# A change to a kernel

A Trainium2 kernel in raw Bass. Each change is traced through the code before it is run; then its result is given, and at the end why.

## The inputs

The reference program's inputs, by name, type and shape:

~~~text
x: float32 [8, 512, 256]
ctx_512: float32 [8, 1601, 128]
L0_attn_Wq: float32 [256, 16, 64]
L0_attn_Wkv_down: float32 [256, 64]
L0_attn_Wk_up: float32 [64, 16, 64]
L0_attn_Wv_up: float32 [64, 16, 64]
L0_attn_Wout: float32 [16, 64, 256]
L0_xattn_Wk: float32 [256, 256]
L0_xattn_bk: float32 [256]
L0_xattn_Wq: float32 [256, 256]
L0_xattn_bq: float32 [256]
L0_xattn_Wv: float32 [256, 256]
L0_xattn_bv: float32 [256]
L0_xattn_Wck: float32 [128, 256]
L0_xattn_bck: float32 [256]
L0_xattn_Wcq: float32 [256, 256]
L0_xattn_bcq: float32 [256]
L0_xattn_Wcv: float32 [128, 256]
L0_xattn_bcv: float32 [256]
L0_xattn_Wp: float32 [256, 256]
L0_xattn_bp: float32 [256]
L0_ffn_router_w: float32 [8, 256]
L0_ffn_router_b: float32 [8]
L0_ffn_experts_inter: float32 [7, 256, 1024]
L0_ffn_experts_out: float32 [7, 1024, 256]
~~~

## The kernel

This version passes the check below. Parts that the changes do not touch are left out, as marked.

~~~python
from contextlib import ExitStack
import concourse.bass as bass
from concourse import mybir
F32 = mybir.dt.float32
F32R = mybir.dt.float32r
BF16 = mybir.dt.bfloat16
I32 = mybir.dt.int32
U32 = mybir.dt.uint32
ALU = mybir.AluOpType
ACT = mybir.ActivationFunctionType
AX = mybir.AxisListType
P = 128
B, S, D = 8, 512, 256
DC = D // P
TT = S // P
H0, HD, LD = 16, 64, 64
PAIRS = H0 // 2
H1, HW = 16, 16
QUADS = H1 // 4
SC, CW = 1601, 128
SCP = SC + 1
CT = -(-SC // P)
LAST = SC - (CT - 1) * P
CH = TT + CT
NE, NX, FI = 8, 7, 1024
FC = FI // P
CAP = (B * S) // NE
SLOTS = NX * CAP
ROW = D + 4
FAR = 65536
WEIGHT_SLOTS = 2
MASKED = -1e30
EPS = 1e-5
RSQRT_SEED = 0x5F3759DF
# ... lines 35 to 38 left out
    def sb(self, name, shape, dt):
        return self.ctx.enter_context(self.nc.sbuf_tensor(name, shape, dt))
    def ps(self, name, shape, dt=F32):
        return self.ctx.enter_context(self.nc.psum_tensor(name, shape, dt))
    def sem(self, name):
        return self.ctx.enter_context(self.nc.semaphore(name))
class Chain:
    def __init__(self, engine, sem, first, passed=None):
        self.engine, self.sem, self.first, self.n, self.passed = engine, sem, first, 0, passed
    def link(self, ins, apart=False):
        self.n += 1
        ins.then_inc(self.sem, 1)
        self.engine.wait_ge(self.sem, self.first + self.n)
        if apart:
            self.engine.sem_inc(self.passed, 1)
def at_least(engine, sem, value):
    if not isinstance(value, int) or value > 0:
        engine.wait_ge(sem, value)
def wait_apart(engine, passed, sem, value):
    engine.wait_ge(sem, value)
    engine.sem_inc(passed, 1)
# ... lines 60 to 63 left out
def slotted_steps(engine, count, slots, body):
    for n in range(slots):
        body(n, n, slots)
    with engine.Fori(1, count // slots - 1) as m:
        for k in range(slots):
            body(m * slots + k, k, slots)
    for k in range(slots):
        body(count - slots + k, k, slots - 1 - k)
LN_LINKS = 14
def norm_stats(nc, chain, x, w):
    link = chain.link
    for t in range(TT):
        last = nc.vector.bn_stats(w["stats"][:, t, :], x[:, t, :])
    link(last, apart=True)
    for t in range(TT):
        last = nc.vector.bn_aggr(w["mv"][:, t, :], w["stats"][:, t, :])
    link(last)
def norm_root(nc, chain, w):
    link = chain.link
    var, y, a = w["var"][:, :], w["rstd"][:, :], w["newton"][:, :]
    link(nc.vector.tensor_scalar_add(var, w["mv"][:, :, 1], EPS))
    link(nc.vector.tensor_scalar(a.bitcast(I32), var.bitcast(I32), 1, None, ALU.logical_shift_right))
    link(nc.vector.tensor_scalar(y.bitcast(I32), a.bitcast(I32), -1.0, float(RSQRT_SEED), ALU.mult, ALU.add))
    for _ in range(3):
        link(nc.vector.scalar_tensor_tensor(out=a, in0=y, scalar=-0.5, in1=y, op0=ALU.mult, op1=ALU.mult))
        link(nc.vector.tensor_tensor(a, a, var, ALU.mult))
        link(nc.vector.scalar_tensor_tensor(out=y, in0=a, scalar=1.5, in1=y, op0=ALU.add, op1=ALU.mult))
def norm_apply(nc, x, xn, w):
    for t in range(TT):
        last = nc.vector.tensor_scalar(xn[:, t, :], x[:, t, :], w["mv"][:, t, 0:1], w["rstd"][:, t:t + 1],
                                       ALU.subtract, ALU.mult)
    return last
def layer_norm(nc, chain, x, xn, w, xn_free=None):
    n0 = chain.n
    norm_stats(nc, chain, x, w)
    norm_root(nc, chain, w)
    assert chain.n - n0 == LN_LINKS
    if xn_free:
        at_least(chain.engine, *xn_free)
    return norm_apply(nc, x, xn, w)
def ln_work(r, tag):
    return {"stats": r.sb(f"stats_{tag}", [P, TT, 6], F32), "mv": r.sb(f"mv_{tag}", [P, TT, 2], F32),
            "var": r.sb(f"var_{tag}", [P, TT], F32), "rstd": r.sb(f"rstd_{tag}", [P, TT], F32),
            "newton": r.sb(f"newton_{tag}", [P, TT], F32)}
# ... lines 108 to 111 left out
def transpose_tokens(nc, xn, ident, pT):
    for d in range(DC):
        for t in range(TT):
            last = nc.tensor.transpose(pT[:, d, t * P:(t + 1) * P], xn[:, t, d * P:(d + 1) * P], ident[:, :])
    return last
# ... lines 117 to 126 left out
        rw = r.sb("p_rw", [NE, D], F32)
# ... lines 128 to 212 left out
            nc.vector.tensor_copy(g["rwT"][:, :, :], pB[:, 2, 0:DC * NE].rearrange("p (c e) -> p c e", c=DC)).then_inc(rw_done, 1)
# ... lines 214 to 242 left out
                    last = nc.tensor.transpose(pB[:, n, q * LD:(q + 1) * LD], w[:, q * P:(q + 1) * P], g["ident"][0:LD, 0:LD])
# ... lines 244 to 246 left out
                last = nc.tensor.transpose(pB[:, 2, c * NE:(c + 1) * NE], rw[:, c * P:(c + 1) * P], g["ident"][0:NE, 0:NE])
# ... lines 248 to 268 left out
        K = 2
# ... lines 270 to 277 left out
        pT = r.ps("a_pT", [P, DC, S])
        pL = r.ps("a_pL", [P, S])
        pV = r.ps("a_pV", [P, TT, LD])
        pQ = r.ps("a_pQ", [P, 4, S])
        x_in, chain_s, xn_ready, tr_done, x_high, x_low = (r.sem(n) for n in (
            "a_x_in", "a_chain", "a_xn_ready", "a_tr_done", "a_x_high", "a_x_low"))
        lat_done, v_done, q_done, high, low, v_ready = (r.sem(n) for n in ("a_lat_done", "a_v_done", "a_q_done", "a_high", "a_low", "a_v_ready"))
        lat_out, passed = r.sem("a_lat_out"), r.sem("a_passed")
# ... lines 286 to 297 left out
            def batch(b, k, follow):
                wait_apart(sp, passed, low, b * JOBS + 1)
                wait_apart(sp, passed, v_ready, b + 1)
                sp.dma_start(g["lat_h"][b], lh[:, :].bitcast(F32)).then_inc(lat_out, 16)
                sp.dma_start(g["lat_l"][b], ll[:, :].bitcast(F32)).then_inc(lat_out, 16)
                sp.dma_start(g["lat_v"][b], v[:, :, :]).then_inc(lat_out, 16)
                for half in range(2):
                    wait_apart(sp, passed, low, b * JOBS + 1 + (half + 1) * HALF)
                    mine = slice(half * HALF, (half + 1) * HALF)
                    for src, dst in ((qh, g["q0h"]), (ql, g["q0l"])):
                        sp.dma_start(dst[bass.ds(b * PAIRS + half * HALF, HALF)].rearrange("q p n -> p q n"),
                                     src[:, mine, :].bitcast(F32)).then_inc(q_out[half], 16)
                    if half == 0 and follow >= 2:
                        wait_apart(sp, passed, xn_ready, b + 2)
                        load_x(b + 2)
# ... lines 313 to 336 left out
            def batch(b, k, follow):
                chain = Chain(dve, chain_s, (b + 1) * LN_LINKS, passed)
                at_least(dve, lat_out, b * 48)
                dve.wait_ge(high, b * JOBS + 1)
                nc.vector.tensor_tensor(ll[:, :], pL[0:LD, :], lh[0:LD, :].bitcast(F32), ALU.subtract).then_inc(low, 1)
                for q in range(PAIRS):
                    if q in NORM_AT and follow:
                        norm_part(b + 1, chain, NORM_AT.index(q))
                    if q == TURN_AT and follow:
                        split_x(b + 1, 1 - k)
                    if q % HALF == 0:
                        at_least(dve, q_out[q // HALF], b * 32)
                    dve.wait_ge(high, b * JOBS + q + 2)
                    nc.vector.tensor_tensor(ql[:, q, :], pQ[:, q % 4, :], qh[:, q, :].bitcast(F32), ALU.subtract).then_inc(low, 1)
# ... lines 351 to 358 left out
            def batch(b, k, follow):
                at_least(act, lat_out, b * 48)
                act.wait_ge(lat_done, b + 1)
                nc.scalar.activation(lh[:, :], pL[:, :], ACT.Copy).then_inc(high, 1)
                act.wait_ge(v_done, b + 1)
                nc.scalar.activation(v[:, :, :], pV[:, :, :], ACT.Copy).then_inc(v_ready, 1)
                for q in range(PAIRS):
                    if q == TURN_AT and follow:
                        turned(b + 1, 1 - k)
                    if q % HALF == 0:
                        at_least(act, q_out[q // HALF], b * 32)
                    act.wait_ge(q_done, b * PAIRS + q + 1)
                    nc.scalar.activation(qh[:, q, :], pQ[:, q % 4, :], ACT.Copy).then_inc(high, 1)
# ... lines 372 to 379 left out
            def batch(b, k, follow):
                pe.wait_ge(x_low, b * DC + DC)
                at_least(pe, low, b * JOBS - JOBS + 1)
                for d in range(DC):
                    last = three_passes(nc, pL[:, :], (g["ddh"][:, d, :, :], g["ddl"][:, d, :, :]), (xh[k][:, d, :], xl[k][:, d, :]),
                                        d == 0, d == DC - 1)
                last.then_inc(lat_done, 1)
                at_least(pe, v_ready, b)
                for t in range(TT):
                    for d in range(DC):
                        toks = slice(t * P, (t + 1) * P)
                        last = three_passes(nc, pV[:, t, :], (xh[k][:, d, toks], xl[k][:, d, toks]),
                                            (g["ddh"][:, d, 0, :], g["ddl"][:, d, 0, :]), d == 0, d == DC - 1)
                last.then_inc(v_done, 1)
                for q in range(PAIRS):
                    if q == TURN_AT and follow:
                        turn(b + 1)
                    at_least(pe, low, b * JOBS + q - 2 if q >= 4 else b * JOBS + q - 3)
                    for d in range(DC):
                        cols = slice(q * P, (q + 1) * P)
                        last = three_passes(nc, pQ[:, q % 4, :], (g["wth"][:, d, cols], g["wtl"][:, d, cols]),
                                            (xh[k][:, d, :], xl[k][:, d, :]), d == 0, d == DC - 1)
                    last.then_inc(q_done, 1)
            slotted_steps(pe, B, K, batch)
def latent_attention(nc, g):
    with ExitStack() as ctx:
        r = Resources(nc, ctx)
        K = 4
# ... lines 408 to 421 left out
        FAR = 3.0e38
# ... lines 423 to 427 left out
        KZ = 2
        q_in = [r.sem(f"b_q_in_{k}") for k in range(K)]
        row_in = [r.sem(f"b_row_in_{k}") for k in range(2)]
        stored = [r.sem(f"b_stored_{k}") for k in range(KZ)]
# ... lines 432 to 438 left out
        PIECES = 4
        ADDS = TT - 1
        MAXIMA = [("both", t) for t in range(2)] + [("one", t, h) for t in range(2, TT) for h in range(2)]
        TURN = ("turn",)
# ... lines 443 to 569 left out
            def store(it, k):
                act.wait_ge(z_ready, it + 1)
                act.dma_start(g["z0"][it], z[k % KZ][:, :]).then_inc(stored[k % KZ], 16)
# ... lines 573 to 608 left out
                    nc.tensor.transpose(pM[0:2 * TT, slot, 0:P], negm[k][:, :], g["ident"][:, :]).then_inc(job_done, 1)
# ... lines 610 to 667 left out
def cross_stage(nc, g, i):
    with ExitStack() as ctx:
# ... lines 670 to 673 left out
        xnT = r.sb("c_xnT", [P, DC, S], F32)
# ... lines 675 to 682 left out
        pO = r.ps("c_pO", [P, TT, D])
        pT = r.ps("c_pT", [P, DC, S])
        pJ = r.ps("c_pJ", [P, 4, 512])
        z_in, x_in, c_in, chain_s, ones_set = (r.sem(n) for n in ("c_z_in", "c_x_in", "c_c_in", "c_chain", "c_ones_set"))
        o_done, xn_ready, tr_done, xnT_ready = (r.sem(n) for n in ("c_o_done", "c_xn_ready", "c_tr_done", "c_xnT_ready"))
        job_done, high, low, vals, ctr = (r.sem(n) for n in ("c_job_done", "c_high", "c_low", "c_vals", "c_ctr"))
        keys_out, cvals_out, vals_out, passed = (r.sem(n) for n in ("c_keys_out", "c_cvals_out", "c_vals_out", "c_passed"))
# ... lines 690 to 761 left out
        def _(pool):
            nc.gpsimd.memset(vx[:, :, :, HW:2 * HW], 1.0).then_inc(ones_set, 1)
        @block.scalar
        def _(act):
            def batch(b):
                for n, job in enumerate(jobs):
# ... lines 768 to 777 left out
                    if job[0] in ("key", "split"):
# ... lines 779 to 783 left out
                        if job[0] == "key":
                            lo, wd = NCOL[job[2]]
                            dst, src, bias = ch[:, job[1], lo:lo + wd], pJ[:, n % 4, 0:wd], g["bias_col"][:, 3, job[1]:job[1] + 1]
                        else:
                            dst, src, bias = sh[:, job[1], job[2], :], pJ[:, n % 4, :], g["bias_col"][:, job[1], job[2]:job[2] + 1]
# ... lines 789 to 791 left out
        def _(dve):
            dve.wait_ge(ones_set, 1)
            def batch(b):
                chain = Chain(dve, chain_s, b * (LN_LINKS + 1), passed)
# ... lines 796 to 811 left out
                for n, job in enumerate(jobs):
                    if n in NORM_AT:
                        norm_part(NORM_AT.index(n))
                    if job[0] in ("key", "split"):
                        at_least(dve, high, b * NSPL + count("split", n + 1))
                        if job[0] == "key":
                            lo, wd = NCOL[job[2]]
                            dst, hi_, src, bias = (cl[:, job[1], lo:lo + wd], ch[:, job[1], lo:lo + wd], pJ[:, n % 4, 0:wd],
                                                   g["bias_col"][:, 3, job[1]:job[1] + 1])
                        else:
                            dst, hi_, src, bias = (sl[:, job[1], job[2], :], sh[:, job[1], job[2], :], pJ[:, n % 4, :],
# ... lines 823 to 825 left out
                    if job[0] in ("cval", "val"):
# ... lines 827 to 830 left out
                        for a in range(2):
# ... lines 832 to 834 left out
                            rows = LAST if job[0] == "cval" and tile == CT - 1 else P
# ... lines 836 to 842 left out
        def _(pe):
            def batch(b):
                for n, job in enumerate(jobs):
# ... lines 846 to 852 left out
                    if job[0] == "ctx":
                        for q in range(4):
                            t = job[1] * 4 + q
                            if t < CT:
                                rows = P if t < CT - 1 else LAST
                                last = nc.tensor.transpose(slot[:, q * P:q * P + rows], c[0:rows, t, :], g["ident"][0:rows, 0:rows])
# ... lines 859 to 872 left out
                    if job[0] == "cval":
                        for a in range(2):
                            t = 2 * job[1] + a
                            if t < CT:
                                rows = P if t < CT - 1 else LAST
# ... lines 878 to 886 left out
                    if job[0] == "split":
                        wt = g[("xWq", "xWk", "xWcq")[job[1]]]
# ... lines 889 to 900 left out
def mixed_attention(nc, g):
    with ExitStack() as ctx:
        r = Resources(nc, ctx)
        K = 3
# ... lines 905 to 910 left out
        part = [r.sb(f"d_part_{k}", [P, 4 * TT, 4], F32) for k in range(K)]
# ... lines 912 to 919 left out
        RISES, FAR = 4, 3.0e38
# ... lines 921 to 927 left out
        in_self, in_cross, in_v, self_row, cross_row, stored = (
# ... lines 929 to 954 left out
        before, between, after = {}, {}, {}
        first, last_of = {}, {}
        FAMILY = {"both": "self", "leap": "cross", "tail": "cross"}
        def add(job, at):
# ... lines 959 to 973 left out
        for it in range(STEPS):
# ... lines 975 to 997 left out
        def _(sp):
# ... lines 999 to 1043 left out
        def _(pool):
# ... lines 1045 to 1065 left out
        def _(dve):
# ... lines 1067 to 1138 left out
        def _(act):
            def copy_sums(it, cross):
# ... lines 1141 to 1143 left out
                nc.scalar.activation(y[:, cross, :], pY[:, :], ACT.Copy).then_inc(y_ready, 1)
            def positive_part(number):
                x = rises[number]
                act.wait_ge(job_done, number + 1)
                if x >= RISES:
                    (_, t, j, a), at = jobs[rise_jobs[x - RISES]]
                    act.wait_ge(job_read, reads[place[("leap", t, j, a), at]] + 1)
                nc.scalar.activation(rise[:, x % RISES, :], pM[:, number % RING, :], ACT.Relu).then_inc(risen, 1)
            for it in range(STEPS):
                for c in range(CH):
                    _, _, lo, n = chunk(c)
                    for j in range(2):
                        act.wait_ge(st_done, (it * CH + c) * 2 + j + 1)
                        nc.scalar.activation(prob[0:n, prob_slot(it, c), 2 * j:2 * j + 2, lo:S], pS[0:n, j, :, lo:S], ACT.Exp,
                                             scale=HW ** -0.5).then_inc(exp_done, 1)
# ... lines 1159 to 1168 left out
        def _(pe):
            def half(a, rows):
                return slice(a * 64, a * 64 + rows)
            def make(number):
# ... lines 1173 to 1178 left out
                if kind == "both":
# ... lines 1180 to 1210 left out
                elif kind == "turn" and job[1] == 0:
                    pe.wait_ge(job_read, reads[last_of["self", at]] + 1)
                    nc.tensor.transpose(pM[0:SELF, slot, 0:P], negm[k][:, 0:SELF], g["ident"][:, :]).then_inc(job_done, 1)
                elif kind == "turn":
                    pe.wait_ge(comb, at + 1)
                    nc.tensor.transpose(pM[0:SELF, slot, 0:P], negm[k][:, SELF:2 * SELF], g["ident"][:, :]).then_inc(job_done, 1)
                else:
                    cross = job[1]
                    pe.wait_ge(y_ready, 2 * at + cross + 1)
                    for t in range(TT):
                        last = nc.tensor.transpose(pM[:, slot, t * P:(t + 1) * P], y[:, cross, t * P:(t + 1) * P], g["ident"][:, :])
# ... lines 1222 to 1253 left out
                for c in range(CH):
                    scores(it, c, 0)
                    for number in before[it, c]:
                        make(number)
                    scores(it, c, 1)
                    for number in between[it, c]:
                        make(number)
                    if c > 0:
                        values(it, c - 1)
                    elif it > 0:
                        values(it - 1, CH - 1)
                    for number in after[it, c]:
                        make(number)
            values(STEPS - 1, CH - 1)
            for number in closing:
                make(number)
# ... lines 1270 to 1485 stand in the diff
def expert_stage(nc, g, i):
    with ExitStack() as ctx:
        r = Resources(nc, ctx)
        K = WEIGHT_SLOTS
        CTT = CAP // P
        wi, wo, weights_in = g["wi"], g["wo"], g["weights_in"]
        rows = [r.sb(f"f_rows_{k}", [P, CTT, ROW], F32) for k in range(K)]
        y = [r.sb(f"f_y_{k}", [P, CTT, D], F32) for k in range(K)]
        wih, wil = (r.sb(f"f_{n}", [P, DC, FI], F32R) for n in ("wih", "wil"))
        woh, wol = (r.sb(f"f_{n}", [P, FC, D], F32R) for n in ("woh", "wol"))
        xh, xl = (r.sb(f"f_{n}", [P, DC, CAP], F32R) for n in ("xh", "xl"))
        hh, hl = (r.sb(f"f_{n}", [P, FC, CAP], F32R) for n in ("hh", "hl"))
        pT = r.ps("f_pT", [P, DC, CAP])
        pH = r.ps("f_pH", [P, 4, CAP])
        pO = r.ps("f_pO", [P, CTT, D])
        rows_in = [r.sem(f"f_rows_in_{k}") for k in range(K)]
        wi_high, wi_low, wo_high, wo_low, x_high, x_low, h_high, h_low = (r.sem(f"f_{n}") for n in (
            "wi_high", "wi_low", "wo_high", "wo_low", "x_high", "x_low", "h_high", "h_low"))
        tr_done, h_done, o_done, y_ready, added = (r.sem(n) for n in ("f_tr_done", "f_h_done", "f_o_done", "f_y_ready", "f_added"))
        passed = r.sem("f_passed")
        block = ctx.enter_context(nc.Block())
        SPLIT_WO = 2
        def experts(engine, body):
            for k in range(K):
                body(k, k, True)
            with engine.Fori(1, NX // K) as m:
                for k in range(K):
                    body(m * K + k, k, True)
            body(NX - 1, 0, False)
        @block.sync
        def _(sp):
            def load_rows(e, k):
                sp.dma_start(rows[k][:, :, :], g["slot_rows"][bass.ds(e * CAP, CAP)].rearrange("(t p) c -> p t c", p=P)).then_inc(rows_in[k], 16)
            def body(e, k):
                wait_apart(sp, passed, wo_low, e - K + 1)
                load_weights(sp, g, i, e, k)
                wait_apart(sp, passed, added, (e - K + 1) * 16 * CTT)
# ... lines 1523 to 1525 left out
            with sp.Fori(1, NX // K) as m:
                for k in range(K):
                    body(m * K + k, k)
            body(NX - 1, 0)
            sp.wait_ge(added, NX * 16 * CTT)
        @block.tensor
        def _(pe):
            def turn(e, k):
                pe.wait_ge(rows_in[k], (e // K) * 16 + 16)
                at_least(pe, x_low, e * DC)
                for d in range(DC):
                    for t in range(CTT):
                        last = nc.tensor.transpose(pT[:, d, t * P:(t + 1) * P], rows[k][:, t, d * P:(d + 1) * P], g["ident"][:, :])
                last.then_inc(tr_done, 1)
            turn(0, 0)
            def body(e, k, follow):
                pe.wait_ge(wi_low, e + 1)
                pe.wait_ge(x_low, e * DC + DC)
                for f in range(FC):
                    at_least(pe, h_low, e * FC + f - 3)
                    for d in range(DC):
                        cols = slice(f * P, (f + 1) * P)
# ... lines 1548 to 1553 left out
                for t in range(CTT):
                    if t == CTT - 1 and follow:
                        turn(e + 1, 1 - k)
                    for f in range(FC):
                        toks = slice(t * P, (t + 1) * P)
                        last = three_passes(nc, pO[:, t, :], (hh[:, f, toks], hl[:, f, toks]), (woh[:, f, :], wol[:, f, :]),
                                            f == 0, f == FC - 1)
                last.then_inc(o_done, 1)
            experts(pe, body)
        @block.scalar
        def _(act):
            def split_wi(e, k):
                act.wait_ge(weights_in[k], (e // K) * 32 + 32)
                at_least(act, h_done, e * FC)
                nc.scalar.activation(wih[:, :, :], wi[k][:, :, :], ACT.Copy).then_inc(wi_high, 1)
            def split_x(e):
                act.wait_ge(tr_done, e + 1)
                for d in range(DC):
                    nc.scalar.activation(xh[:, d, :], pT[:, d, :], ACT.Copy).then_inc(x_high, 1)
            split_wi(0, 0)
            split_x(0)
            def body(e, k, follow):
                for f in range(FC):
                    if f == SPLIT_WO:
                        at_least(act, o_done, e)
                        nc.scalar.activation(woh[:, :, :], wo[k][:, :, :], ACT.Copy).then_inc(wo_high, 1)
                    act.wait_ge(h_done, e * FC + f + 1)
                    if f == 0:
                        at_least(act, o_done, e)
# ... lines 1583 to 1588 left out
        def _(dve):
            def split_wi(e, k):
                dve.wait_ge(wi_high, e + 1)
                nc.vector.tensor_tensor(wil[:, :, :], wi[k][:, :, :], wih[:, :, :].bitcast(F32), ALU.subtract).then_inc(wi_low, 1)
            def split_x(e):
                for d in range(DC):
                    dve.wait_ge(x_high, e * DC + d + 1)
                    nc.vector.tensor_tensor(xl[:, d, :], pT[:, d, :], xh[:, d, :].bitcast(F32), ALU.subtract).then_inc(x_low, 1)
            split_wi(0, 0)
            split_x(0)
            def body(e, k, follow):
                for f in range(FC):
                    if f == SPLIT_WO:
                        dve.wait_ge(wo_high, e + 1)
                        nc.vector.tensor_tensor(wol[:, :, :], wo[k][:, :, :], woh[:, :, :].bitcast(F32), ALU.subtract).then_inc(wo_low, 1)
                    dve.wait_ge(h_high, e * FC + f + 1)
                    nc.vector.scalar_tensor_tensor(out=hl[:, f, :], in0=pH[:, f % 4, :], scalar=0.0, in1=hh[:, f, :].bitcast(F32),
                                                   op0=ALU.max, op1=ALU.subtract).then_inc(h_low, 1)
# ... lines 1607 to 1609 left out
                dve.wait_ge(o_done, e + 1)
# ... lines 1611 to 1616 left out
        def _(pool):
            def body(e, k, follow):
                pool.wait_ge(y_ready, e + 1)
                at_least(pool, added, e * 16 * CTT)
                pool.sem_inc(passed, 1)
                for t in range(CTT):
                    pool.indirect_dma_start(
                        out=i["out"].rearrange("b s d -> (b s) d"),
                        out_offset=bass.IndirectOffsetOnAxis(ap=rows[k][:, t, D + 1:D + 2].bitcast(U32), axis=0),
                        in_=y[k][:, t, :], in_offset=None, bounds_check=B * S - 1, oob_is_err=False,
                        compute_op=ALU.add).then_inc(added, 16)
# ... lines 1628 to 1642 left out
            "ident": r.sb("ident", [P, P], F32), "identb": r.sb("identb", [P, P], BF16),
# ... lines 1644 to 1646 left out
            "before": r.sb("before", [P, P], BF16), "onesb": r.sb("onesb", [P, P], BF16), "ones": r.sb("ones", [P, P], F32),
            "tok": r.sb("tok", [P, TT], I32), "slot0": r.sb("slot0", [P, TT, NE], I32), "prio": r.sb("prio", [P, TT, NE], I32),
            "bias_col": r.sb("bias_col", [P, 4, DC], F32), "bias_row": r.sb("bias_row", [P, 3, D], F32),
            "router_bias": r.sb("router_bias", [P, NE], F32), "rwT": r.sb("rwT", [P, DC, NE], F32),
            "wp": r.sb("wp", [P, DC, D], F32),
            "x_res": r.sb("x_res", [P, B * TT * D], F32),
# ... lines 1653 to 1697 left out
~~~

## The check

Each version is built for the chip and then run in the instruction-level simulator with its race detector on. The run must end, and the outputs must be finite and agree with the reference within bounds. A version can fail by a data race, a semaphore race, a deadlock, NaN or inf, wrong values, a read of memory that it has not written, or a refusal by the build. The simulator fills memory that was never written with NaN and refuses most reads of bytes that still belong to an earlier tile. The race detector takes semaphore waits and drains, with what follows from them, as order. Queue order serves between TensorE's matmuls and transposes, except in the row-tile case below; on another engine it does not order a compute instruction's write after an earlier compute instruction's read, whatever the distance. It also counts as data races, when nothing orders them, two engines on one PSUM bank and 32-partition quadrant, reads included; two matmuls from different row tiles of one tiling mode into one bank and quadrant; and two Pool instructions in which different Q7 cores both read or both write the same 16 partitions, the cores being counted from each operand's start partition. A wait on an engine's compute instruction covers its earlier compute instructions. Most reads of SBUF or PSUM bytes last written under another tensor's name are refused, padding included.

## Change 1, to the kernel above

~~~diff
--- before.py
+++ after.py
@@ -1270,216 +1270,296 @@
 def route_stage(nc, g, i):
     with ExitStack() as ctx:
         r = Resources(nc, ctx)
-        K = 2
-        z = [r.sb(f"e_z_{k}", [P, TT, D], F32) for k in range(K)]
-        zT = r.sb("e_zT", [P, DC, S], F32)
-        x = [r.sb(f"e_x_{k}", [P, TT, D], F32) for k in range(K)]
-        rows = [r.sb(f"e_rows_{k}", [P, 2, TT, ROW], F32) for k in range(K)]
+        GROUPS = ((0,), (1, 2), (3, 4), (5, 6), (7,))
+        NG, GB = len(GROUPS), 2
+        GT = GB * TT
+        KZ, KT, KR, KX = 3, 2, 3, 2
+        z = [r.sb(f"e_z_{k}", [P, TT, D], F32) for k in range(KZ)]
+        zT = [r.sb(f"e_zT_{k}", [P, DC, S], F32) for k in range(KT)]
+        x = [r.sb(f"e_x_{k}", [P, GT, D], F32) for k in range(KX)]
+        rows = [r.sb(f"e_rows_{k}", [P, 2, GT, ROW], F32) for k in range(KR)]
         xnT = r.sb("e_xnT", [P, DC, S], F32)
-        o = r.sb("e_o", [P, TT, D], F32)
-        w = ln_work(r, "e")
-        def small(name, dt=F32, shape=(P, TT, NE)):
+        stats, mv = r.sb("e_stats", [P, GT, 6], F32), r.sb("e_mv", [P, GT, 2], F32)
+        var, rstd, newton = (r.sb(f"e_{n}", [P, GT], F32) for n in ("var", "rstd", "newton"))
+        def small(name, dt=F32, shape=(P, GT, NE)):
             return r.sb(f"e_{name}", list(shape), dt)
         lg, wt, rest, eq, s1, s2, gt, both, where, pick = (small(n) for n in (
             "lg", "wt", "rest", "eq", "s1", "s2", "gt", "both", "where", "pick"))
         mask = small("mask", BF16)
-        run = small("run", BF16, (P, TT + 1, NE))
-        top, tot, noop = (small(n, F32, (P, TT)) for n in ("top", "tot", "noop"))
-        idx = [small(f"idx_{k}", I32, (P, 2, TT)) for k in range(K)]
-        pO = r.ps("e_pO", [P, TT, D])
+        run = small("run", BF16, (P, GT + 1, NE))
+        top, tot, noop = (small(n, F32, (P, GT)) for n in ("top", "tot", "noop"))
+        idx = [small(f"idx_{k}", I32, (P, 2, GT)) for k in range(KR)]
+        pO = [r.ps(f"e_pO_{k}", [P, TT, D]) for k in range(KT)]
         pT = r.ps("e_pT", [P, DC, S])
-        pZ = r.ps("e_pZ", [P, DC, S])
-        pL = r.ps("e_pL", [P, TT, NE])
-        pC = r.ps("e_pC", [P, TT, NE])
-        z_in = [r.sem(f"e_z_in_{k}") for k in range(K)]
-        front_chain, back_chain, pad_set, o_done, xn_ready, tr_done, xnT_ready = (r.sem(n) for n in (
-            "e_front_chain", "e_back_chain", "e_pad_set", "e_o_done", "e_xn_ready", "e_tr_done", "e_xnT_ready"))
-        lg_done, lg_ready, ex_ready, mask_ready, pos_done, copied, sent_ready, o_ready, sent, stored = (r.sem(n) for n in (
-            "e_lg_done", "e_lg_ready", "e_ex_ready", "e_mask_ready", "e_pos_done", "e_copied", "e_sent_ready", "e_o_ready",
-            "e_sent", "e_stored"))
-        zt_done, zT_ready, passed = r.sem("e_zt_done"), r.sem("e_zT_ready"), r.sem("e_passed")
+        pL = r.ps("e_pL", [P, GT, NE])
+        pC = r.ps("e_pC", [P, GT, NE])
+        z_in = [r.sem(f"e_z_in_{k}") for k in range(KZ)]
+        chain_sem, turned, taken, o_done, x_ready, xn_ready = (r.sem(n) for n in (
+            "e_chain", "e_turned", "e_taken", "e_o_done", "e_x_ready", "e_xn_ready"))
+        lg_done, lg_ready, ex_ready, mask_ready, pos_done, copied, sent_ready, out_ready = (r.sem(n) for n in (
+            "e_lg_done", "e_lg_ready", "e_ex_ready", "e_mask_ready", "e_pos_done", "e_copied", "e_sent_ready", "e_out_ready"))
+        sent = [r.sem(f"e_sent_{k}") for k in range(KR)]
+        stored = r.sem("e_stored")
+        passed = r.sem("e_passed")
         block = ctx.enter_context(nc.Block())
-        FRONT_LINKS, BACK_LINKS = LN_LINKS + 1, 36
-        def over_tiles(a):
-            return a.unsqueeze(2).broadcast_to([P, TT, NE])
+        def tiles(b):
+            for batches_of in GROUPS:
+                if b in batches_of:
+                    j = batches_of.index(b)
+                    return slice(j * TT, (j + 1) * TT)
+        def group_of(b):
+            return next(n for n in range(NG) if b in GROUPS[n])
+        def through(n):
+            return GROUPS[n][-1] + 1 if n >= 0 else 0
+        def batches_of_buffer(n, slots):
+            return sum(len(GROUPS[m]) for m in range(n % slots, n + 1, slots)) if n >= 0 else 0
+        uses = [("z", 0)] + [("z", b + 1) for b in GROUPS[0]]
+        for n in range(NG):
+            if n + 1 < NG:
+                uses += [("z", b + 1) for b in GROUPS[n + 1] if b + 1 < B]
+            uses += [("n", b) for b in GROUPS[n]]
+        use = {key: n for n, key in enumerate(uses)}
         @block.sync
         def _(sp):
-            def load(b, k):
+            def load(b):
                 for q in range(QUADS):
-                    sp.dma_start(z[k][:, :, q * 4 * HW:(q + 1) * 4 * HW],
-                                 g["z1"][b * QUADS + q].rearrange("p (t n) -> p t n", t=TT)).then_inc(z_in[k], 16)
-            for k in range(K):
-                load(k, k)
+                    sp.dma_start(z[b % KZ][:, :, q * 4 * HW:(q + 1) * 4 * HW],
+                                 g["z1"][b * QUADS + q].rearrange("p (t n) -> p t n", t=TT)).then_inc(z_in[b % KZ], 16)
+            def reload(b):
+                wait_apart(sp, passed, turned, use["z", b - KZ] + 1)
+                load(b)
+            def store(n):
+                wait_apart(sp, passed, out_ready, n + 1)
+                at_least(sp, stored, through(n - 1) * 16)
+                for b in GROUPS[n]:
+                    sp.dma_start(i["out"][b].rearrange("(t p) d -> p t d", p=P), x[n % KX][:, tiles(b), :]).then_inc(stored, 16)
+            for b in range(KZ):
+                load(b)
             for k in range(WEIGHT_SLOTS):
                 load_weights(sp, g, i, k, k)
-            def batch(b, k, follow):
-                if follow >= 2:
-                    wait_apart(sp, passed, zt_done, b + 1)
-                    load(b + 2, k)
-                wait_apart(sp, passed, o_ready, b + 1)
-                sp.dma_start(i["out"][b].rearrange("(t p) d -> p t d", p=P), o[:, :, :]).then_inc(stored, 16)
-            slotted_steps(sp, B, K, batch)
+            reload(3)
+            reload(4)
+            reload(5)
+            store(0)
+            reload(6)
+            store(1)
+            reload(7)
+            for n in range(2, NG):
+                store(n)
             sp.wait_ge(stored, B * 16)
         @block.scalar
         def _(act):
             def copy_z(b):
-                act.wait_ge(zt_done, b + 1)
-                at_least(act, o_done, b)
+                act.wait_ge(turned, use["z", b] + 1)
+                at_least(act, o_done, b - KT + 1)
                 for d in range(DC):
-                    nc.scalar.activation(zT[:, d, :], pZ[:, d, :], ACT.Copy).then_inc(zT_ready, 1)
-            for b in range(2):
-                copy_z(b)
-            def batch(b, k, follow):
-                act.wait_ge(tr_done, b + 1)
+                    nc.scalar.activation(zT[b % KT][:, d, :], pT[:, d, :], ACT.Copy).then_inc(taken, 1)
+            def copy_xn(b):
+                act.wait_ge(turned, use["n", b] + 1)
+                at_least(act, lg_done, b)
                 for d in range(DC):
-                    nc.scalar.activation(xnT[:, d, :], pT[:, d, :], ACT.Copy).then_inc(xnT_ready, 1)
-                if follow >= 2:
-                    copy_z(b + 2)
-                act.wait_ge(lg_ready, b + 1)
-                nc.scalar.activation(wt[:, :, :], lg[:, :, :], ACT.Exp).then_inc(ex_ready, 1)
-            slotted_steps(act, B, K, batch)
+                    nc.scalar.activation(xnT[:, d, :], pT[:, d, :], ACT.Copy).then_inc(taken, 1)
+            def exponentials(n):
+                act.wait_ge(lg_ready, n + 1)
+                nt = len(GROUPS[n]) * TT
+                nc.scalar.activation(wt[:, 0:nt, :], lg[:, 0:nt, :], ACT.Exp).then_inc(ex_ready, 1)
+            copy_z(0)
+            for b in GROUPS[0]:
+                copy_z(b + 1)
+            for n in range(NG):
+                ahead = [b + 1 for b in GROUPS[n + 1] if b + 1 < B] if n + 1 < NG else []
+                for b in ahead[:1]:
+                    copy_z(b)
+                if n > 0:
+                    exponentials(n - 1)
+                for b in ahead[1:]:
+                    copy_z(b)
+                for b in GROUPS[n]:
+                    copy_xn(b)
+            exponentials(NG - 1)
         @block.vector
         def _(dve):
             V = nc.vector
             nc.vector.memset(run[:, :, :], 0.0)
-            for k in range(K):
+            for k in range(KR):
                 last = nc.vector.memset(rows[k][:, :, :, D + 2:ROW], 0.0)
-            last.then_inc(pad_set, 1)
-            dve.wait_ge(pad_set, 1)
-            def front(b, k):
-                chain = Chain(dve, front_chain, b * FRONT_LINKS, passed)
-                dve.wait_ge(o_done, b + 1)
-                chain.link(V.tensor_tensor(x[k][:, :, :].rearrange("p t d -> p (t d)"), pO[:, :, :].rearrange("p t d -> p (t d)"),
-                                           g["x_res"][:, bass.ds(b * (TT * D), TT * D)], ALU.add))
-                layer_norm(nc, chain, x[k], rows[k][:, 0, :, 0:D], w,
-                           xn_free=(sent, (b - K + 1) * 16 * 2 * TT)).then_inc(xn_ready, 1)
-                assert chain.n == FRONT_LINKS
-            front(0, 0)
-            def batch(b, k, follow):
-                if follow:
-                    front(b + 1, 1 - k)
-                chain = Chain(dve, back_chain, b * BACK_LINKS, passed)
-                link = chain.link
-                dve.wait_ge(xn_ready, b + 1)
-                dve.wait_ge(lg_done, b + 1)
-                link(V.tensor_tensor(lg[:, :, :], pL[:, :, :], g["router_bias"][:, :].unsqueeze(1).broadcast_to([P, TT, NE]), ALU.add))
-                link(V.tensor_reduce(top[:, :], lg[:, :, :], AX.X, ALU.max))
-                V.tensor_tensor(lg[:, :, :], lg[:, :, :], over_tiles(top[:, :]), ALU.subtract).then_inc(lg_ready, 1)
-                dve.wait_ge(ex_ready, b + 1)
-                link(V.tensor_reduce(tot[:, :], wt[:, :, :], AX.X, ALU.add))
-                link(V.reciprocal(tot[:, :], tot[:, :]))
-                link(V.tensor_tensor(wt[:, :, :], wt[:, :, :], over_tiles(tot[:, :]), ALU.mult))
+            chain = Chain(dve, chain_sem, 0, passed)
+            link = chain.link
+            link(last)
+            def front(n):
+                xs, nt = x[n % KX], len(GROUPS[n]) * TT
+                at_least(dve, stored, through(n - KX) * 16)
+                for b in GROUPS[n]:
+                    dve.wait_ge(o_done, b + 1)
+                    V.tensor_tensor(xs[:, tiles(b), :].rearrange("p t d -> p (t d)"), pO[b % KT][:, :, :].rearrange("p t d -> p (t d)"),
+                                    g["x_res"][:, b * (TT * D):(b + 1) * (TT * D)], ALU.add).then_inc(x_ready, 1)
+                    dve.wait_ge(x_ready, b + 1)
+                    for t in range(tiles(b).start, tiles(b).stop):
+                        last = V.bn_stats(stats[:, t, :], xs[:, t, :])
+                link(last, apart=True)
+                for t in range(nt):
+                    last = V.bn_aggr(mv[:, t, :], stats[:, t, :])
+                link(last)
+                v, y, a = var[:, 0:nt], rstd[:, 0:nt], newton[:, 0:nt]
+                link(V.tensor_scalar_add(v, mv[:, 0:nt, 1], EPS))
+                link(V.tensor_scalar(a.bitcast(I32), v.bitcast(I32), 1, None, ALU.logical_shift_right))
+                link(V.tensor_scalar(y.bitcast(I32), a.bitcast(I32), -1.0, float(RSQRT_SEED), ALU.mult, ALU.add))
+                for _ in range(3):
+                    link(V.scalar_tensor_tensor(out=a, in0=y, scalar=-0.5, in1=y, op0=ALU.mult, op1=ALU.mult))
+                    link(V.tensor_tensor(a, a, v, ALU.mult))
+                    link(V.scalar_tensor_tensor(out=y, in0=a, scalar=1.5, in1=y, op0=ALU.add, op1=ALU.mult))
+                at_least(dve, sent[n % KR], batches_of_buffer(n - KR, KR) * 16 * 2 * TT)
+                for b in GROUPS[n]:
+                    for t in range(tiles(b).start, tiles(b).stop):
+                        last = V.tensor_scalar(rows[n % KR][:, 0, t, 0:D], xs[:, t, :], mv[:, t, 0:1], rstd[:, t:t + 1],
+                                               ALU.subtract, ALU.mult)
+                    last.then_inc(xn_ready, 1)
+            def back(n):
+                gb = len(GROUPS[n])
+                nt = gb * TT
+                xs, rw, ix = x[n % KX], rows[n % KR], idx[n % KR]
+                def part(a):
+                    return a[:, 0:nt, :]
+                def flat(a):
+                    return a[:, 0:nt]
+                def over(a):
+                    return a.unsqueeze(2).broadcast_to([P, nt, NE])
+                def by_batch(a):
+                    return a[:, 0:nt, :].rearrange("p (g t) n -> p g t n", t=TT)
+                def each_batch(a):
+                    return a[:, :, :].unsqueeze(1).broadcast_to([P, gb, TT, NE])
+                dve.wait_ge(xn_ready, GROUPS[n][-1] + 1)
+                dve.wait_ge(lg_done, GROUPS[n][-1] + 1)
+                link(V.tensor_tensor(part(lg), part(pL), g["router_bias"][:, :].unsqueeze(1).broadcast_to([P, nt, NE]), ALU.add))
+                link(V.tensor_reduce(flat(top), part(lg), AX.X, ALU.max))
+                V.tensor_tensor(part(lg), part(lg), over(flat(top)), ALU.subtract).then_inc(lg_ready, 1)
+                dve.wait_ge(ex_ready, n + 1)
+                link(V.tensor_reduce(flat(tot), part(wt), AX.X, ALU.add))
+                link(V.reciprocal(flat(tot), flat(tot)))
+                link(V.tensor_tensor(part(wt), part(wt), over(flat(tot)), ALU.mult))
                 src = wt
-                for n, sel in enumerate((s1, s2)):
-                    m = rows[k][:, n, :, D]
-                    link(V.tensor_reduce(m, src[:, :, :], AX.X, ALU.max))
-                    link(V.tensor_tensor(eq[:, :, :], src[:, :, :], over_tiles(m), ALU.is_equal))
-                    link(V.tensor_tensor(eq[:, :, :], eq[:, :, :], g["prio"][:, :, :], ALU.mult))
-                    link(V.tensor_reduce(top[:, :], eq[:, :, :], AX.X, ALU.max))
-                    link(V.tensor_tensor(sel[:, :, :], eq[:, :, :], over_tiles(top[:, :]), ALU.is_equal))
-                    if n == 0:
-                        link(V.scalar_tensor_tensor(out=rest[:, :, :], in0=sel[:, :, :], scalar=-2.0, in1=wt[:, :, :],
+                for c, sel in enumerate((s1, s2)):
+                    m = rw[:, c, 0:nt, D]
+                    link(V.tensor_reduce(m, part(src), AX.X, ALU.max))
+                    link(V.tensor_tensor(part(eq), part(src), over(m), ALU.is_equal))
+                    link(V.tensor_tensor(by_batch(eq), by_batch(eq), each_batch(g["prio"]), ALU.mult))
+                    link(V.tensor_reduce(flat(top), part(eq), AX.X, ALU.max))
+                    link(V.tensor_tensor(part(sel), part(eq), over(flat(top)), ALU.is_equal))
+                    if c == 0:
+                        link(V.scalar_tensor_tensor(out=part(rest), in0=part(sel), scalar=-2.0, in1=part(wt),
                                                     op0=ALU.mult, op1=ALU.add))
                         src = rest
-                link(V.tensor_tensor(both[:, :, :], s1[:, :, :], s2[:, :, :], ALU.add))
-                link(V.tensor_scalar(gt[:, :, :], wt[:, :, :], 0.0, None, ALU.is_gt))
-                link(V.tensor_tensor(mask[:, :, :], both[:, :, :], gt[:, :, :], ALU.mult))
-                link(V.tensor_copy(run[:, 0, :], run[:, TT, :]))
-                for t in range(TT):
+                link(V.tensor_tensor(part(both), part(s1), part(s2), ALU.add))
+                link(V.tensor_scalar(part(gt), part(wt), 0.0, None, ALU.is_gt))
+                link(V.tensor_tensor(part(mask), part(both), part(gt), ALU.mult))
+                if n > 0:
+                    link(V.tensor_copy(run[:, 0, :], run[:, len(GROUPS[n - 1]) * TT, :]))
+                for t in range(nt):
                     ins = V.tensor_tensor(run[:, t + 1, :], run[:, t, :], mask[:, t, :], ALU.add)
-                    if t == TT - 1:
+                    if t == nt - 1:
                         ins.then_inc(mask_ready, 1)
-                        dve.wait_ge(mask_ready, b + 1)
+                        dve.wait_ge(mask_ready, n + 1)
                     else:
                         link(ins)
-                link(V.tensor_tensor(noop[:, :], both[:, :, NX], wt[:, :, NX], ALU.mult))
-                at_least(dve, stored, b * 16)
-                for t in range(TT):
-                    last = V.scalar_tensor_tensor(out=o[:, t, :], in0=rows[k][:, 0, t, 0:D], scalar=noop[:, t:t + 1],
-                                                  in1=x[k][:, t, :], op0=ALU.mult, op1=ALU.add)
-                last.then_inc(o_ready, 1)
-                for n in range(2):
-                    last = V.tensor_copy(rows[k][:, n, :, D + 1].bitcast(I32), g["tok"][:, :])
-                link(last)
-                link(V.tensor_scalar_add(g["tok"][:, :], g["tok"][:, :], float(S)))
-                dve.wait_ge(pos_done, b + 1)
-                link(V.tensor_scalar(eq[:, :, :], pC[:, :, :], float(CAP), None, ALU.is_lt))
-                link(V.tensor_tensor(eq[:, :, :], eq[:, :, :], gt[:, :, :], ALU.mult))
-                link(V.tensor_tensor(where[:, :, :], pC[:, :, :], g["slot0"][:, :, :], ALU.add))
-                link(V.tensor_tensor(where[:, :, :], where[:, :, :], eq[:, :, :], ALU.mult))
-                link(V.tensor_scalar_add(where[:, :, :], where[:, :, :], float(FAR)))
-                for n, sel in enumerate((s1, s2)):
-                    link(V.tensor_tensor(pick[:, :, :], where[:, :, :], sel[:, :, :], ALU.mult))
-                    link(V.tensor_reduce(top[:, :], pick[:, :, :], AX.X, ALU.add))
-                    ins = V.tensor_copy(idx[k][:, n, :], top[:, :])
-                    if n == 0:
+                link(V.tensor_tensor(flat(noop), both[:, 0:nt, NX], wt[:, 0:nt, NX], ALU.mult))
+                for t in range(nt):
+                    last = V.scalar_tensor_tensor(out=xs[:, t, :], in0=rw[:, 0, t, 0:D], scalar=noop[:, t:t + 1],
+                                                  in1=xs[:, t, :], op0=ALU.mult, op1=ALU.add)
+                last.then_inc(out_ready, 1)
+                for b in GROUPS[n]:
+                    for c in range(2):
+                        last = V.tensor_copy(rw[:, c, tiles(b), D + 1].bitcast(I32), g["tok"][:, :])
+                    link(last)
+                    link(V.tensor_scalar_add(g["tok"][:, :], g["tok"][:, :], float(S)))
+                dve.wait_ge(pos_done, n + 1)
+                link(V.tensor_scalar(part(eq), part(pC), float(CAP), None, ALU.is_lt))
+                link(V.tensor_tensor(part(eq), part(eq), part(gt), ALU.mult))
+                link(V.tensor_tensor(by_batch(where), by_batch(pC), each_batch(g["slot0"]), ALU.add))
+                link(V.tensor_tensor(part(where), part(where), part(eq), ALU.mult))
+                link(V.tensor_scalar_add(part(where), part(where), float(FAR)))
+                for c, sel in enumerate((s1, s2)):
+                    link(V.tensor_tensor(part(pick), part(where), part(sel), ALU.mult))
+                    link(V.tensor_reduce(flat(top), part(pick), AX.X, ALU.add))
+                    ins = V.tensor_copy(ix[:, c, 0:nt], flat(top))
+                    if c == 0:
                         link(ins)
                     else:
                         ins.then_inc(sent_ready, 1)
-                        dve.wait_ge(sent_ready, b + 1)
-                assert chain.n == BACK_LINKS, chain.n
-            slotted_steps(dve, B, K, batch)
+                        dve.wait_ge(sent_ready, n + 1)
+            front(0)
+            for n in range(NG):
+                if n + 1 < NG:
+                    front(n + 1)
+                back(n)
         @block.tensor
         def _(pe):
-            def turn_z(b, k):
-                pe.wait_ge(z_in[k], (b // K) * (16 * QUADS) + 16 * QUADS)
-                at_least(pe, zT_ready, b * DC)
+            def turn_z(b):
+                pe.wait_ge(z_in[b % KZ], (b // KZ + 1) * (16 * QUADS))
+                at_least(pe, taken, use["z", b] * DC)
                 for d in range(DC):
                     for t in range(TT):
-                        last = nc.tensor.transpose(pZ[:, d, t * P:(t + 1) * P], z[k][:, t, d * P:(d + 1) * P], g["ident"][:, :])
-                last.then_inc(zt_done, 1)
+                        last = nc.tensor.transpose(pT[:, d, t * P:(t + 1) * P], z[b % KZ][:, t, d * P:(d + 1) * P], g["ident"][:, :])
+                last.then_inc(turned, 1)
             def output(b):
-                pe.wait_ge(zT_ready, b * DC + DC)
-                at_least(pe, front_chain, (b - 1) * FRONT_LINKS + 1)
+                if b + 1 < B:
+                    turn_z(b + 1)
+                pe.wait_ge(taken, (use["z", b] + 1) * DC)
+                at_least(pe, x_ready, b - KT + 1)
                 for t in range(TT):
                     for d in range(DC):
-                        last = nc.tensor.matmul(pO[:, t, :], zT[:, d, t * P:(t + 1) * P], g["wp"][:, d, :],
+                        last = nc.tensor.matmul(pO[b % KT][:, t, :], zT[b % KT][:, d, t * P:(t + 1) * P], g["wp"][:, d, :],
                                                 start=d == 0, stop=d == DC - 1)
                 last.then_inc(o_done, 1)
-            def logits(b, k):
+            def logits(b):
+                n = group_of(b)
                 pe.wait_ge(xn_ready, b + 1)
-                at_least(pe, xnT_ready, b * DC)
-                transpose_tokens(nc, rows[k][:, 0, :, 0:D], g["ident"], pT).then_inc(tr_done, 1)
-                pe.wait_ge(xnT_ready, b * DC + DC)
-                at_least(pe, lg_ready, b)
+                at_least(pe, taken, use["n", b] * DC)
+                transpose_tokens(nc, rows[n % KR][:, 0, tiles(b), 0:D], g["ident"], pT).then_inc(turned, 1)
+                pe.wait_ge(taken, (use["n", b] + 1) * DC)
+                at_least(pe, lg_ready, n)
                 for t in range(TT):
                     for d in range(DC):
-                        last = nc.tensor.matmul(pL[:, t, :], xnT[:, d, t * P:(t + 1) * P], g["rwT"][:, d, :],
+                        last = nc.tensor.matmul(pL[:, tiles(b).start + t, :], xnT[:, d, t * P:(t + 1) * P], g["rwT"][:, d, :],
                                                 start=d == 0, stop=d == DC - 1)
                 last.then_inc(lg_done, 1)
-            def positions(b):
-                pe.wait_ge(mask_ready, b + 1)
-                for t in range(TT):
+            def positions(n):
+                pe.wait_ge(mask_ready, n + 1)
+                for t in range(len(GROUPS[n]) * TT):
                     nc.tensor.matmul(pC[:, t, :], g["before"][:, :], mask[:, t, :], start=True, stop=False)
                     last = nc.tensor.matmul(pC[:, t, :], g["onesb"][:, :], run[:, t, :], start=False, stop=True)
                 last.then_inc(pos_done, 1)
-            turn_z(0, 0)
-            output(0)
-            turn_z(1, 1)
-            def batch(b, k, follow):
-                if follow:
-                    output(b + 1)
-                logits(b, k)
-                if not (isinstance(b, int) and b == 0):
-                    positions(b - 1)
-                if follow >= 2:
-                    turn_z(b + 2, k)
-            slotted_steps(pe, B, K, batch)
-            positions(B - 1)
+            turn_z(0)
+            for b in GROUPS[0]:
+                output(b)
+            for n in range(NG):
+                if n + 1 < NG:
+                    for b in GROUPS[n + 1]:
+                        output(b)
+                if n > 0:
+                    positions(n - 1)
+                for b in GROUPS[n]:
+                    logits(b)
+            positions(NG - 1)
         @block.gpsimd
         def _(pool):
-            def batch(b, k, follow):
-                wait_apart(pool, passed, xn_ready, b + 1)
-                nc.gpsimd.tensor_copy(rows[k][:, 1, :, 0:D], rows[k][:, 0, :, 0:D]).then_inc(copied, 1)
-                pool.wait_ge(sent_ready, b + 1)
-                wait_apart(pool, passed, copied, b + 1)
-                for n in range(2):
-                    for t in range(TT):
-                        pool.indirect_dma_start(
-                            out=g["slot_rows"], out_offset=bass.IndirectOffsetOnAxis(ap=idx[k][:, n, t:t + 1].bitcast(U32), axis=0),
-                            in_=rows[k][:, n, t, :], in_offset=None, bounds_check=SLOTS - 1, oob_is_err=False).then_inc(sent, 16)
-            slotted_steps(pool, B, K, batch)
-            pool.wait_ge(sent, B * 16 * 2 * TT)
+            def twice(n):
+                for b in GROUPS[n]:
+                    wait_apart(pool, passed, xn_ready, b + 1)
+                    nc.gpsimd.tensor_copy(rows[n % KR][:, 1, tiles(b), 0:D], rows[n % KR][:, 0, tiles(b), 0:D]).then_inc(copied, 1)
+            twice(0)
+            for n in range(NG):
+                if n + 1 < NG:
+                    twice(n + 1)
+                wait_apart(pool, passed, sent_ready, n + 1)
+                wait_apart(pool, passed, copied, GROUPS[n][-1] + 1)
+                for b in GROUPS[n]:
+                    for c in range(2):
+                        for t in range(tiles(b).start, tiles(b).stop):
+                            pool.indirect_dma_start(
+                                out=g["slot_rows"], out_offset=bass.IndirectOffsetOnAxis(ap=idx[n % KR][:, c, t:t + 1].bitcast(U32), axis=0),
+                                in_=rows[n % KR][:, c, t, :], in_offset=None, bounds_check=SLOTS - 1, oob_is_err=False).then_inc(sent[n % KR], 16)
+            for n in range(NG - KR, NG):
+                pool.wait_ge(sent[n % KR], batches_of_buffer(n, KR) * 16 * 2 * TT)
 def load_weights(sp, g, i, e, k):
     sp.dma_start(g["wi"][k][:, :, :], i["wi"][e].rearrange("(c p) f -> p c f", p=P)).then_inc(g["weights_in"][k], 16)
     sp.dma_start(g["wo"][k][:, :, :], i["wo"][e].rearrange("(c p) d -> p c d", p=P)).then_inc(g["weights_in"][k], 16)
~~~

### Trace

1. The hunks in order.
- Setup: five groups (0), (1,2), (3,4), (5,6), (7); GT=8. Slots: z three, zT two, x two (8 tiles), rows and idx three. `o` and `pZ` go; `pO` becomes two tensors; `pL`, `pC` hold 8 tiles.
- Semaphores: `turned`, `taken` cover z and xn in one `pT`; `x_ready`, `out_ready` and `sent[k]` are new.
- SP: unrolled loads, reloads and stores from x.
- ACT: copies in `uses` order, exp per group.
- DVE: `front(n)`, `back(n)` on one chain.
- PE: `turn_z(b+1)` inside `output(b)`, `positions` before `logits`.
- Pool: `twice` one group ahead, scatters on `sent[n % KR]`.

2. PSUM. pO is 2 x [4,256] fp32 = 2 x 4 KiB, four banks; pT takes two; pL and pC are 256 bytes each. With a bank each the total is 8, the same as before (pO 2, pT 2, pZ 2, 1, 1). The raw allocator's granule is not printed. The a-stage gives a hint: a_pV is 1 KiB and precedes a_pQ, whose slots must each sit in one bank, so the allocator realigns there. Could pL and pC share a bank? `logits` of group n may run while `back(n-1)` reads pC, which would then collide. The printed lines do not show sharing, so this remains a residual risk.

3. SBUF. z +4096, zT +4096, x +8192, rows 16640 to 49920 (+33280), o -4096: about 45 KiB plus small tensors. The stage's big tensors come to about 91 KB. Printed globals are x_res 32 KiB, wi/wo 32 KiB and some KiB more. That is well under about 208 KiB, though some globals are unseen.

4. Does pT's shared numbering agree on both engines? `uses` gives z0=0, z1=1, z2=2, z3=3, n0=4, z4=5, z5=6, n1=7, n2=8, z6=9, z7=10, n3..n7=11..15. PE: turn 0; output(0) turns 1; output(1), output(2) turn 2, 3; logits 0; outputs 3, 4 turn 4, 5; logits 1, 2; outputs 5, 6 turn 6, 7; logits 3, 4; output 7 turns none; logits 5, 6, 7. ACT: z0, z1, z2, z3, xn0, z4, exp0, z5, xn1, xn2, z6, exp1, z7, xn3, xn4, exp2, xn5, xn6, exp3, xn7, exp4. The orders are equal. Each copy adds 2 to `taken`, so `at_least(pe, taken, use["z", b] * DC)` means the previous tenant was read.

5. Buffers of the front. zT[b%2]: the copy waits `o_done, b - KT + 1`; b=4 waits 3, so output(2) is over. pO[b%2]: output(4) waits x_ready 3, so batch 2's add is over. z slots: reload(6) waits turned 4, the end of z3. `z_in[0]` for b=6 needs 3*64=192, which loads 0, 3 and 6 supply; each reload follows a turn that waited the earlier 64, so the counts cannot mix.

6. Can the queues lock? SP holds reload(6) behind store(0) and reload(7) behind store(1). out_ready 1 comes from back(0), before its `pos_done` wait. It needs front(1) (o_done 3), lg_done 1 and exp(0). ACT reaches exp(0) after z4, turned in output(3), whose reload precedes store(0). That closes. output(6) needs z7, hence store(1), hence out_ready 2 from back(1). back(1) needs front(2) (o_done 5), lg_done 3 and exp(1). ACT reaches exp(1) after z6, which needs only store(0), and z7's copy comes after exp(1). None of these waits on output(6). Then positions(1) follows and back(1) gets pos_done 2.

7. Later trips. front(2) waits stored 16, front(3) waits 48, front(4) waits 80: through(0)=1, through(1)=3, through(2)=5. Each `store(n)` first waits the earlier total, so no later DMA fills in. output(7) needs x_ready 6 from front(3), which needs o_done 7 at most and pos_done 2 via back(1). positions(3) needs back(3) after front(4), with o_done 8 already given. No cycle appears.

8. Scatter counts: a batch sends 8 DMAs, 128. front(3) waits sent[0] at 1*128, front(4) waits sent[1] at 2*128. The closing waits are 2, 3 and 3 batches on buffers 2, 0 and 1, matching groups {2}, {0,3}, {1,4}. Pool's `twice(n+1)` needs front(n+1), which waits only on group n-2's sends, already issued. Group 3's sends follow DVE's wait on group 0's, so increments are ordered.

9. Writes after reads on DVE, where queue order gives nothing. front(1) rewrites mv and rstd after front(0)'s unwaited `tensor_scalar` reads. Before that, `dve.wait_ge(x_ready, b + 1)` and the stats link intervene, and a wait on an instruction covers earlier ones. x is rewritten in place in back(n) after the xn_ready wait; front(n+2) overwrites x after `stored`, whose DMA followed out_ready. rows[n%3]: `sent` covers Pool's scatter and copy, and lg_done in back(n-3) covers PE's transposes. noop is rewritten many links later. tok: `link(last)` covers both copies before the add.

10. Cross-engine scratch. wt: ACT writes group n after lg_ready n+1, behind every linked read of back(n-1). lg: ex_ready was waited. xnT: `at_least(act, lg_done, b)`. mask and run: rewritten after pos_done. pL: `at_least(pe, lg_ready, n)` means the previous group was read; pC: mask_ready n+1 lies behind the linked reads of pC. Start flags on pL and pC run group by group in turn, so the bits lose no open sum, per the Trainium skill's PSUM page.

11. Values and shapes. run[0] takes run[4] at n=1 and run[8] at n=2, 3, 4, the last entry of the previous group; n=0 uses the memset zero. Counts stay at most 32 in bf16, exact. tok advances 512 per batch. prio and slot0 repeat per batch via `each_batch`. Those operands have three free dims; the DVE scalar-operand page names the layout `s3s3d3_tt` as three 3-D patterns, and the SBUF page carries partitions separately, so three free dims fit. Only pC is a PSUM input there.

12. First reads. Scatter rows: columns 0:D by DVE (c=0) and Pool (c=1), D by the reduce, D+1 by tok, D+2 on by the memset over all GT tiles of three buffers, closed by `link(last)`. One-batch groups touch only 0:nt. Pool's copies start at partition 0 throughout, so cores keep their own partitions.

13. Weighing. No fault was followed to a failure. The remaining doubts are bank granularity for pL/pC and the builder's view of the 4-D operands. The riskiest new access is the add into x[n%2] over the region still being stored; `at_least(dve, stored, through(n - KX) * 16)` closes it. The forecast is a pass.

Verdict before the run: it passes the check (chance of passing: 86 in 100).

### Result

The version passed the check. It also gave the right result on a Trainium2 chip.

## Why change 1 passed

A near version failed with a semaphore race:

~~~text
SemaphoreRace: DVE (I-32545) waits for semaphore $237 e_sent >= 128, which can be met by Pool (I-33293) (incremented it to 16), Pool (I-33296) (incremented it to 32), Pool (I-33299) (incremented it to 48), Pool (I-33302) (incremented it to 64), Pool (I-33305) (incremented it to 80), Pool (I-33308) (incremented it to 96), Pool (I-33311) (incremented it to 112), Pool (I-33314) (incremented it to 128) and also by Pool (I-33351) (incremented it to 272), Pool (I-33354) (incremented it to 288), Pool (I-33357) (incremented it to 304), Pool (I-33360) (incremented it to 320), Pool (I-33363) (incremented it to 336), Pool (I-33366) (incremented it to 352), Pool (I-33369) (incremented it to 368), Pool ( [cut]
~~~

From that version to this one (the hunks that bear on the fault; 4 others are left out):

~~~diff
--- before.py
+++ after.py
@@ -1295,9 +1295,10 @@
         pC = r.ps("e_pC", [P, GT, NE])
         z_in = [r.sem(f"e_z_in_{k}") for k in range(KZ)]
-        chain_sem, pad_set, turned, taken, o_done, x_ready, xn_ready = (r.sem(n) for n in (
-            "e_chain", "e_pad_set", "e_turned", "e_taken", "e_o_done", "e_x_ready", "e_xn_ready"))
-        lg_done, lg_ready, ex_ready, mask_ready, pos_done, copied, sent_ready, out_ready, sent, stored = (r.sem(n) for n in (
-            "e_lg_done", "e_lg_ready", "e_ex_ready", "e_mask_ready", "e_pos_done", "e_copied", "e_sent_ready", "e_out_ready",
-            "e_sent", "e_stored"))
+        chain_sem, turned, taken, o_done, x_ready, xn_ready = (r.sem(n) for n in (
+            "e_chain", "e_turned", "e_taken", "e_o_done", "e_x_ready", "e_xn_ready"))
+        lg_done, lg_ready, ex_ready, mask_ready, pos_done, copied, sent_ready, out_ready = (r.sem(n) for n in (
+            "e_lg_done", "e_lg_ready", "e_ex_ready", "e_mask_ready", "e_pos_done", "e_copied", "e_sent_ready", "e_out_ready"))
+        sent = [r.sem(f"e_sent_{k}") for k in range(KR)]
+        stored = r.sem("e_stored")
         passed = r.sem("e_passed")
         block = ctx.enter_context(nc.Block())
@@ -1311,4 +1312,6 @@
         def through(n):
             return GROUPS[n][-1] + 1 if n >= 0 else 0
+        def batches_of_buffer(n, slots):
+            return sum(len(GROUPS[m]) for m in range(n % slots, n + 1, slots)) if n >= 0 else 0
         uses = [("z", 0)] + [("z", b + 1) for b in GROUPS[0]]
         for n in range(NG):
@@ -1403,5 +1409,5 @@
                     link(V.tensor_tensor(a, a, v, ALU.mult))
                     link(V.scalar_tensor_tensor(out=y, in0=a, scalar=1.5, in1=y, op0=ALU.add, op1=ALU.mult))
-                at_least(dve, sent, through(n - KR) * 16 * 2 * TT)
+                at_least(dve, sent[n % KR], batches_of_buffer(n - KR, KR) * 16 * 2 * TT)
                 for b in GROUPS[n]:
                     for t in range(tiles(b).start, tiles(b).stop):
@@ -1552,6 +1558,7 @@
                             pool.indirect_dma_start(
                                 out=g["slot_rows"], out_offset=bass.IndirectOffsetOnAxis(ap=idx[n % KR][:, c, t:t + 1].bitcast(U32), axis=0),
-                                in_=rows[n % KR][:, c, t, :], in_offset=None, bounds_check=SLOTS - 1, oob_is_err=False).then_inc(sent, 16)
-            pool.wait_ge(sent, B * 16 * 2 * TT)
+                                in_=rows[n % KR][:, c, t, :], in_offset=None, bounds_check=SLOTS - 1, oob_is_err=False).then_inc(sent[n % KR], 16)
+            for n in range(NG - KR, NG):
+                pool.wait_ge(sent[n % KR], batches_of_buffer(n, KR) * 16 * 2 * TT)
 def load_weights(sp, g, i, e, k):
     sp.dma_start(g["wi"][k][:, :, :], i["wi"][e].rearrange("(c p) f -> p c f", p=P)).then_inc(g["weights_in"][k], 16)
~~~

It could most easily have broken where `front(3)` overwrites `rows[0]` while the group 0 scatters that read it may still be in flight.

In the near version all scatters incremented one `e_sent`, and `front(3)` waited `at_least(dve, sent, through(n - KR) * 16 * 2 * TT)`, which is 1·16·8 = 128. `front(3)` runs after `back(1)`, so `sent_ready` has already let Pool issue group 1's 16 scatters beside group 0's 8. Eight completions from either group reach 128. The message says this: the increments up to 128 meet the wait, "and also" those to 272, 288 and on, which lie in group 1's range of 144 to 384.

The passing version gives each buffer its own `sent[n % KR]`. `sent[0]` counts groups 0 and 3 only, and group 3's scatters need `back(3)`, which comes after that wait. The wait for 128 is then exactly group 0. `front(4)` waits for 256 on `sent[1]`, all of group 1, before group 4 can send.

The rule is the message's, and the Trainium skill's DMA page states it too: two DMAs in flight sharing a semaphore can fill each other's count. Harm from the near version on a chip was not run.

The trace in hindsight. The forecast was right. Step 8 decided it: it counts 128 on `sent[0]`, 256 on `sent[1]`, closing waits of 2, 3 and 3 batches, and closes with "Group 3's sends follow DVE's wait on group 0's", which makes the count exact once each buffer has its own semaphore. The near version had that order too, but its shared count also took group 1's sends, which can be issued before the wait. Step 13 named the x buffer as the riskiest access, while the near run failed at `e_sent`. Step 2 rested on unprinted allocator behaviour for `pL` and `pC`, and step 3 on partly unseen globals. The pass settles that the build fits, that the 4-D operands are accepted, and that the detector sees no `pL`/`pC` bank conflict; the chip run gave the right result.

To carry over. When a change lets DMAs of several buffers be in flight at once, check each wait below the total: could completions of a later buffer fill the count? If so, the count needs a semaphore per buffer, or the later completions must be ordered after the wait or after the increments that it counts.
